# A change to a kernel

A Trainium2 kernel in raw Bass. Each change is traced through the code before it is run; then its result is given, and at the end why.

## The inputs

From the reference program:

~~~python
kernel_name = 'mk_conv_seq_d4_conv_nchw256_d85dd5'
~~~

The reference program's inputs, by name, type and shape:

~~~text
x: float32 [1, 256, 64, 64]
L0_conv_Wf: float32 [256, 256]
L0_conv_Wg: float32 [256, 256]
L0_conv_Wh: float32 [256, 256]
L0_conv_Wv: float32 [256, 256]
L0_conv_Wm: float32 [256, 256]
L1_conv_wq: float32 [32, 256]
L1_conv_bq: float32 [32]
L1_conv_wk: float32 [32, 256]
L1_conv_bk: float32 [32]
L1_conv_wv: float32 [256, 256]
L1_conv_bv: float32 [256]
L1_conv_gamma: float32 [1]
L2_conv_Wq: float32 [256, 256]
L2_conv_bq: float32 [256]
L2_conv_Wk: float32 [256, 256]
L2_conv_bk: float32 [256]
L2_conv_Wv: float32 [256, 256]
L2_conv_bv: float32 [256]
L2_conv_Wo: float32 [256, 256]
L2_conv_bo: float32 [256]
L3_conv_g_w: float32 [128, 256]
L3_conv_g_b: float32 [128]
L3_conv_theta_w: float32 [128, 256]
L3_conv_theta_b: float32 [128]
L3_conv_phi_w: float32 [128, 256]
L3_conv_phi_b: float32 [128]
L3_conv_W_w: float32 [256, 128]
L3_conv_W_b: float32 [256]
~~~

## The kernel

This version passes the check below.

~~~python
import concourse.bass as bass
from concourse import mybir
from contextlib import ExitStack
F32 = mybir.dt.float32
F32R = mybir.dt.float32r
ALU = mybir.AluOpType
ACT = mybir.ActivationFunctionType
AX = mybir.AxisListType
C, T, P = 256, 4096, 128
CH = C // P
LB = 512
NB = T // LB
NC = T // P
GRID = 16
RING = 8
STACK32 = dict(q_parts=((0, 0, 0), (0, 32, 1), (0, 64, 0)), k_parts=((0, 0, 0), (0, 32, 0), (0, 64, 1)),
               products=((0, 0, 96),), shift=(0, 96), shift_product=0, k_slots=1, q_slots=1)
STACK64 = dict(q_parts=((0, 0, 0), (0, 64, 1), (1, 0, 0)), k_parts=((0, 0, 0), (0, 64, 0), (1, 0, 1)),
               products=((0, 0, 128), (1, 1, 64)), shift=(1, 64), shift_product=1, k_slots=2, q_slots=2)
STACK128 = dict(q_parts=((0, 0, 0), (1, 0, 1)), k_parts=((0, 0, 0), (1, 0, 1)),
                products=((0, 0, 128), (0, 1, 128), (1, 0, 128)), shift=(2, 0), shift_product=None,
                k_slots=2, q_slots=2)
PE_GROUPS = (1, 3, 5, 7)
NOT_PE = tuple(c for c in range(NC) if c // 4 not in PE_GROUPS)
EVEN = tuple(range(0, NC, 2))
LAYERS = (
    dict(heads=8, dq=32, dv=32, scale=32 ** -0.5, pe_groups=PE_GROUPS, pool_chunks=NOT_PE, **STACK32),
    dict(heads=1, dq=32, dv=256, scale=1.0, pe_groups=(), pool_chunks=EVEN, **STACK32),
    dict(heads=4, dq=64, dv=64, scale=64 ** -0.5, pe_groups=(), pool_chunks=EVEN, **STACK64),
    dict(heads=1, dq=128, dv=128, scale=1.0, pe_groups=(), pool_chunks=EVEN, **STACK128),
)
B_L1_QK, B_L1_V, B_GAMMA, B_L2_Q, B_L2_K, B_L2_V, B_L2_O = 0, 1, 3, 4, 6, 8, 10
B_L3_Q, B_L3_K, B_L3_V, B_L3_O, B_ZERO, B_COLS = 12, 13, 14, 15, 17, 18
K_IDENT, K_ONES, K_SUM32, K_SUM64, K_COLS = 0, P, 2 * P, 2 * P + 32, 2 * P + 96
def wait_count(eng, sem, value):
    if isinstance(value, int) and value <= 0:
        return
    eng.wait_ge(sem, value)
class Memory:
    def __init__(self, nc, ctx):
        def sb(name, shape, dt=F32):
            return ctx.enter_context(nc.sbuf_tensor(name, shape, dt))
        self.x = sb("x", [P, CH, T])
        self.qk = sb("qk", [P, 27 * 1024], F32R)
        self.v = sb("v", [P, 8192])
        self.probs = sb("probs", [P, RING, LB])
        self.sums = sb("sums", [P, 2, 2, LB])
        self.total = sb("total", [P, LB])
        self.z = sb("z", [P, 2, LB])
        self.recip = sb("recip", [P, LB])
        self.bias = sb("bias", [P, B_COLS])
        self.const = sb("const", [P, K_COLS])
        self.rowmax = sb("rowmax", [P, 4, NB])
        self.negmax = sb("negmax", [P, 4])
        self.shift = sb("shift", [P, 4, 2])
        self.ones2 = sb("ones2", [2, P], F32R)
        self.psum = [ctx.enter_context(nc.psum_tensor(f"bank{i}", [P, 2, LB], F32)) for i in range(4)]
        def dram(name, shape, dt):
            return nc.dram_tensor(name, shape, dt, kind="Internal").ap()
        self.q_dram = dram("q_dram", (2, C, T), F32)
        self.k_dram = dram("k_dram", (2, C, T), F32)
        self.v_dram = dram("v_dram", (T, C), F32)
        self.z_dram = dram("z_dram", (C, T), F32)
    def bank(self, i):
        return self.psum[i // 2][:, i % 2, :]
def load_phase(nc, sem, m, x, bias, const):
    loaded = sem("inputs_loaded")
    with nc.Block() as block:
        @block.sync
        def _(sp):
            for half in range(CH):
                sp.dma_start(m.x[:, half, :], x[half * P:(half + 1) * P, :]).then_inc(loaded, 16)
            sp.dma_start(m.bias[:, :], bias).then_inc(loaded, 16)
            sp.dma_start(m.const[:, :], const).then_inc(loaded, 16)
            sp.wait_ge(loaded, 64)
def weights_view(m, cols):
    return m.probs[:, :, :].rearrange("p a b -> p (a b)")[:, 0:CH * cols].rearrange("p (k n) -> p k n", k=CH)
def passes(eng, trips, body):
    body(0)
    if trips > 1:
        with eng.Fori(1, trips) as trip:
            body(trip)
def project_phase(nc, sem, m, layer, w):
    cfg = LAYERS[layer]
    cols = w.shape[1]
    wt = weights_view(m, cols)
    hi = [m.qk[:, s * LB:(s + 1) * LB] for s in range(4)]
    lo = [m.qk[:, (4 + s) * LB:(5 + s) * LB] for s in range(4)]
    vs = [m.v[:, s * LB:(s + 1) * LB] for s in range(4)]
    w_loaded = sem(f"w_loaded{layer}")
    qk_done, hi_done, lo_done = sem(f"qk_done{layer}"), sem(f"hi_done{layer}"), sem(f"lo_done{layer}")
    v_done, v_copied = sem(f"v_done{layer}"), sem(f"v_copied{layer}")
    qk_stored = [sem(f"qk_stored{layer}_{s}") for s in range(4)]
    v_stored = [sem(f"v_stored{layer}_{s}") for s in range(4)]
    groups, rows = ((2, P), (1, 64), (4, P), (2, P))[layer]
    trips, body = ((1, 32), (2, 4), (4, 8), (4, 4))[layer]
    trip_px = body // groups * LB
    stores = (4, 4, 2, 2)[layer]
    v_trips, v_body = (4, 4) if layer == 0 else (1, NC)
    v_col = (2 * C, 64, 2 * C, C)[layer]
    v_n = LB if layer == 0 else cfg["heads"] * cfg["dv"]
    def bias_of(i):
        col = (B_ZERO, B_L1_QK, B_L2_Q + i % groups, B_L3_Q + i % groups)[layer]
        return m.bias[0:rows, col:col + 1]
    with nc.Block() as block:
        @block.tensor
        def _(pe):
            pe.wait_ge(w_loaded, 16 * CH)
            def qk_tiles(trip):
                for i in range(body):
                    wait_count(pe, lo_done, trip * body + i - 3)
                    for k in range(CH):
                        if layer == 0:
                            lhs, rhs = m.x[:, k, i * P:(i + 1) * P], wt[:, k, 0:LB]
                        else:
                            lhs = wt[:, k, i % groups * rows:(i % groups + 1) * rows]
                            rhs = m.x[:, k, bass.ds(trip * trip_px + i // groups * LB, LB)]
                        mm = nc.tensor.matmul(m.bank(i % 4)[0:rows, :], lhs, rhs, start=k == 0, stop=k == CH - 1)
                    mm.then_inc(qk_done, 1)
            def v_tiles(trip):
                for i in range(v_body):
                    wait_count(pe, v_copied, trip * v_body + i - 3)
                    for k in range(CH):
                        if layer == 0:
                            lhs = wt[:, k, v_col + i % CH * P:v_col + (i % CH + 1) * P]
                            rhs = m.x[:, k, bass.ds(trip * (2 * LB) + i // CH * LB, LB)]
                        else:
                            lhs, rhs = m.x[:, k, i * P:(i + 1) * P], wt[:, k, v_col:v_col + v_n]
                        mm = nc.tensor.matmul(m.bank(4 + i % 4)[:, 0:v_n], lhs, rhs, start=k == 0, stop=k == CH - 1)
                    mm.then_inc(v_done, 1)
            passes(pe, trips, qk_tiles)
            passes(pe, v_trips, v_tiles)
        @block.scalar
        def _(act):
            def round_hi(trip):
                for i in range(body):
                    act.wait_ge(qk_done, trip * body + i + 1)
                    wait_count(act, qk_stored[i % 4], (trip * (body // 4) + i // 4) * (16 * stores))
                    nc.scalar.activation(hi[i % 4][0:rows, :], m.bank(i % 4)[0:rows, :], ACT.Identity,
                                         bias=bias_of(i)).then_inc(hi_done, 1)
            passes(act, trips, round_hi)
        @block.vector
        def _(dve):
            def round_lo(trip):
                for i in range(body):
                    dve.wait_ge(hi_done, trip * body + i + 1)
                    nc.vector.scalar_tensor_tensor(out=lo[i % 4][0:rows, :], in0=m.bank(i % 4)[0:rows, :],
                                                   scalar=bias_of(i), in1=hi[i % 4][0:rows, :],
                                                   op0=ALU.add, op1=ALU.subtract).then_inc(lo_done, 1)
            def copy_v(trip):
                for i in range(v_body):
                    dve.wait_ge(v_done, trip * v_body + i + 1)
                    wait_count(dve, v_stored[i % 4], (trip * (v_body // 4) + i // 4) * 16)
                    nc.vector.tensor_copy(vs[i % 4][:, 0:v_n], m.bank(4 + i % 4)[:, 0:v_n]).then_inc(v_copied, 1)
            passes(dve, trips, round_lo)
            passes(dve, v_trips, copy_v)
        @block.sync
        def _(sp):
            for k in range(CH):
                sp.dma_start(wt[:, k, :], w[k * P:(k + 1) * P, :]).then_inc(w_loaded, 16)
            def store_qk(trip):
                for i in range(body):
                    sp.wait_ge(lo_done, trip * body + i + 1)
                    for part, tile in enumerate((hi[i % 4], lo[i % 4])):
                        if layer == 0:
                            at = (slice(i % 2 * P, (i % 2 + 1) * P), slice(i // 2 * C, (i // 2 + 1) * C))
                            moves = ((m.q_dram[part][at], tile[:, 0:C]), (m.k_dram[part][at], tile[:, C:2 * C]))
                        else:
                            px = bass.ds(trip * trip_px + i // groups * LB, LB)
                            if layer == 1:
                                moves = ((m.q_dram[part, 0:32, px], tile[0:32, :]), (m.k_dram[part, 0:32, px], tile[32:64, :]))
                            else:
                                g = i % groups
                                half = g % (groups // 2) * P
                                to = m.q_dram if g < groups // 2 else m.k_dram
                                moves = ((to[part, half:half + P, px], tile[:, :]),)
                        for dst, src in moves:
                            sp.dma_start(dst, src.bitcast(F32)).then_inc(qk_stored[i % 4], 16)
            v_tokens = m.v_dram.rearrange("(j h p) n -> h p j n", h=CH, p=P)
            def store_v(trip):
                for i in range(v_body):
                    sp.wait_ge(v_copied, trip * v_body + i + 1)
                    if layer == 0:
                        dst = v_tokens[i % CH][:, bass.ds(trip * 4 + i // CH * 2, 2), :]
                        src = vs[i % 4].rearrange("p (j n) -> p j n", j=2)
                    else:
                        dst, src = m.v_dram[i * P:(i + 1) * P, 0:v_n], vs[i % 4][:, 0:v_n]
                    sp.dma_start(dst, src).then_inc(v_stored[i % 4], 16)
            passes(sp, trips, store_qk)
            passes(sp, v_trips, store_v)
            for s in range(4):
                sp.wait_ge(qk_stored[s], trips * (body // 4) * 16 * stores)
                sp.wait_ge(v_stored[s], v_trips * (v_body // 4) * 16)
def attention_phase(nc, sem, m, layer):
    cfg = LAYERS[layer]
    H, dq, dv, products = cfg["heads"], cfg["dq"], cfg["dv"], cfg["products"]
    ks, qs = cfg["k_slots"], cfg["q_slots"]
    U = H * NB
    NT, per_row = 4 * T // LB, T // LB
    accs = -(-dv // P)
    width = min(dv, P)
    col_tiles = P // width
    shift_slot, shift_row = cfg["shift"]
    b_slots = max(qs, shift_slot + 1)
    n_q, n_k = len(cfg["q_parts"]), len(cfg["k_parts"])
    pool_chunks = cfg["pool_chunks"]
    pe_groups = cfg["pe_groups"]
    vec_chunks = tuple(c for c in range(NC) if c not in pool_chunks and c // 4 not in pe_groups)
    n_pool, n_vec = len(pool_chunks) - 1, max(len(vec_chunks) - 1, 0)
    group = col_tiles
    groups = NC // group
    FOLD_TILE, FOLD_AT = 13, 12
    fold_bank, shift_bank = m.bank(FOLD_TILE % 3), m.bank(3 + NC % 3)
    tiles_at = [[k for k in range(NT) if k * 29 // NT == c] for c in range(NC)]
    vec_at = [[j for j in range(n_vec) if min(vec_chunks[j + 1] + 2, NC - 1) == c] for c in range(NC)]
    at = 0
    def take(n):
        nonlocal at
        at += n
        return m.qk[:, at - n:at]
    k_still = take(ks * T).rearrange("p (s n) -> p s n", s=ks)
    k_move = take(2 * ks * T) if H > 1 else None
    q_still = take(qs * LB).rearrange("p (s n) -> p s n", s=qs)
    q_move = take(2 * b_slots * LB)
    v_head = m.v[:, 0:NC * dv].rearrange("p (c d) -> p c d", c=NC)
    rounded = m.shift[:, :, :].bitcast(F32R)
    def score_bank(c):
        return m.bank(3 + c % 3)
    def sum_step(chunks, engine, j):
        early, whole = m.sums[:, engine, 0, :], m.sums[:, engine, 1, :]
        n_early = len([c for c in chunks[1:] if c < FOLD_AT])
        before = m.probs[:, chunks[0] % RING, :] if j == 0 else early if j <= n_early else whole
        return early if j < n_early else whole, before, m.probs[:, chunks[j + 1] % RING, :]
    def moving_q(u, slot, r0, r1):
        return q_move[r0:r1, bass.ds(u % 2 * (b_slots * LB) + slot * LB, LB)]
    def moving_k(b, slot, rows, col):
        if H == 1:
            return k_still[0:rows, slot, col:col + LB]
        return k_move[0:rows, bass.ds(b // NB % 2 * (ks * T) + slot * T + col, LB)]
    def max_bank(k):
        return m.bank((k if k < FOLD_TILE else k + 1) % 3)
    pe_sum = m.bank(7)
    acc = [m.bank(6), m.bank(7)][0:accs]
    s = {n: sem(f"{n}{layer}") for n in (
        "ones_ready", "max_ready", "max_taken", "max_chained", "shift_ready", "shift_moved", "shift_copied",
        "scores_ready", "probs_ready", "values_done", "values_copied", "pool_summed", "vec_summed",
        "totals", "den_ready", "den_copied", "inverted", "z_ready", "z_stored", "k_moving_in", "q_moving_in")}
    q_still_in = [sem(f"q_still_in{layer}_{t}") for t in range(4)]
    k_still_in = [sem(f"k_still_in{layer}_{t}") for t in range(4)]
    v_in = [sem(f"v_in{layer}_{t}") for t in range(4)]
    def units(eng, unit):
        unit(0, True, False)
        with eng.Fori(1, U - 1) as u:
            unit(u, False, False)
        unit(U - 1, False, True)
    with nc.Block() as block:
        @block.tensor
        def _(pe):
            def max_tile(b, k):
                t, part = k // per_row, k % per_row
                if k == 0:
                    if H > 1:
                        pe.wait_ge(s["k_moving_in"], (b // NB + 1) * (16 * n_k))
                    elif isinstance(b, int) and b == 0:
                        for piece in range(4):
                            pe.wait_ge(k_still_in[piece], 16 * n_k)
                if part == 0:
                    pe.wait_ge(q_still_in[t], (b + 1) * (16 * n_q))
                if k == FOLD_TILE + 2:
                    wait_count(pe, s["den_copied"], b - 1)
                else:
                    wait_count(pe, s["max_taken"], b * NT + k - (1 if k in (FOLD_TILE, FOLD_TILE + 1) else 2))
                for i, (sk, sq, rows) in enumerate(products):
                    mm = nc.tensor.matmul(max_bank(k), q_still[0:rows, sq, t * P:(t + 1) * P],
                                          moving_k(b, sk, rows, part * LB), start=i == 0, stop=i == len(products) - 1)
                mm.then_inc(s["max_ready"], 1)
            def shift_rows(b):
                pe.wait_ge(s["shift_ready"], b + 1)
                wait_count(pe, s["probs_ready"], b * NC - 2)
                for t in range(4):
                    mm = nc.tensor.matmul(shift_bank[0:2, t * P:(t + 1) * P], m.shift[:, t, :],
                                          m.const[:, K_IDENT:K_IDENT + P], start=True, stop=True)
                mm.then_inc(s["shift_moved"], 1)
            def scores(u, c):
                if c == 0:
                    pe.wait_ge(s["shift_copied"], u + 1)
                    pe.wait_ge(s["q_moving_in"], (u + 1) * (16 * n_q))
                if c % 8 == 0:
                    pe.wait_ge(k_still_in[c // 8], (u // NB + 1) * (16 * n_k))
                if c != 2:
                    wait_count(pe, s["probs_ready"], u * NC + (c - 1 if c < 2 else c - 2))
                out = score_bank(c)
                for i, (sk, sq, rows) in enumerate(products):
                    rows += 2 * (i == cfg["shift_product"])
                    last = i == len(products) - 1 and cfg["shift_product"] is not None
                    mm = nc.tensor.matmul(out, k_still[0:rows, sk, c * P:(c + 1) * P], moving_q(u, sq, 0, rows),
                                          start=i == 0, stop=last)
                if cfg["shift_product"] is None:
                    mm = nc.tensor.matmul(out, m.ones2[:, :], moving_q(u, shift_slot, 0, 2), start=False, stop=True)
                mm.then_inc(s["scores_ready"], 1)
            def values(u, g):
                pe.wait_ge(s["probs_ready"], u * NC + group * (g + 1))
                if g == 0:
                    wait_count(pe, s["values_copied"], u)
                if g * group % 8 == 0:
                    pe.wait_ge(v_in[g * group // 8], (u // NB + 1) * 16)
                for c in range(group * g, group * (g + 1)):
                    r = c % group * width
                    for a in range(accs):
                        mm = nc.tensor.matmul(acc[a][r:r + width, :], v_head[:, c, a * P:a * P + width],
                                              m.probs[:, c % RING, :], start=c < group, stop=c >= NC - group)
                if g in pe_groups:
                    for c in range(group * g, group * (g + 1)):
                        r = c % group * width
                        mm = nc.tensor.matmul(pe_sum[r:r + width, :], m.const[:, K_SUM32:K_SUM32 + width],
                                              m.probs[:, c % RING, :], start=g == pe_groups[0], stop=g == pe_groups[-1])
                mm.then_inc(s["values_done"], 1)
            def denominators(u):
                pe.wait_ge(s["totals"], u + 1)
                pe.wait_ge(s["values_copied"], u + 1)
                if not (isinstance(u, int) and u >= U - 2):
                    pe.wait_ge(s["max_taken"], (u + 2) * NT + FOLD_TILE - 2)
                mm = nc.tensor.matmul(fold_bank[0:width, :], m.const[:, K_ONES:K_ONES + width], m.total[:, :],
                                      start=True, stop=True)
                if col_tiles > 1:
                    k = K_SUM32 if width == 32 else K_SUM64
                    mm = nc.tensor.matmul(fold_bank[width:2 * width, :], m.const[:, k:k + width], m.z[:, 0, :],
                                          start=True, stop=True)
                mm.then_inc(s["den_ready"], 1)
            def unit(u, first, last):
                for c in range(NC):
                    scores(u, c)
                    if not last:
                        for k in tiles_at[c]:
                            if k == FOLD_TILE and not first:
                                denominators(u - 1)
                            max_tile(u + 1, k)
                    elif c == FOLD_AT:
                        denominators(u - 1)
                    if c == NC - 1 and not last:
                        shift_rows(u + 1)
                    if (c + 1) % group == 0:
                        g = c // group
                        if g > 0:
                            values(u, g - 1)
                        elif not first:
                            values(u - 1, groups - 1)
            pe.wait_ge(s["ones_ready"], 1)
            for k in range(NT):
                max_tile(0, k)
            shift_rows(0)
            units(pe, unit)
            values(U - 1, groups - 1)
            denominators(U - 1)
        @block.scalar
        def _(act):
            def copy_shift(u):
                act.wait_ge(s["shift_moved"], u + 1)
                nc.scalar.activation(moving_q(u, shift_slot, shift_row, shift_row + 2), shift_bank[0:2, :],
                                     ACT.Copy).then_inc(s["shift_copied"], 1)
            def free_probs(u, c):
                if c % group == 0:
                    wait_count(act, s["values_done"], u * groups + (c - RING) // group + 1)
                before = c - RING
                uu = u if before >= 0 else u - 1
                before %= NC
                if before in pool_chunks:
                    wait_count(act, s["pool_summed"], uu * n_pool + max(pool_chunks.index(before), 1))
                elif before in vec_chunks:
                    wait_count(act, s["vec_summed"], uu * n_vec + max(vec_chunks.index(before), 1))
            def copy_values(u):
                act.wait_ge(s["values_done"], (u + 1) * groups)
                wait_count(act, s["z_stored"], u * (16 * accs))
                for a in range(accs):
                    op = nc.scalar.activation(m.z[:, a, :], acc[a], ACT.Copy)
                if pe_groups:
                    wait_count(act, s["totals"], u)
                    op = nc.scalar.activation(m.sums[:, 1, 1, :], pe_sum, ACT.Copy)
                op.then_inc(s["values_copied"], 1)
            def copy_denominators(u):
                act.wait_ge(s["den_ready"], u + 1)
                wait_count(act, s["z_ready"], u)
                op = nc.scalar.activation(m.recip[0:width, :], fold_bank[0:width, :], ACT.Copy)
                if col_tiles > 1:
                    op = nc.scalar.activation(m.z[0:width, 0, :], fold_bank[width:2 * width, :], ACT.Copy)
                op.then_inc(s["den_copied"], 1)
            def store_z(u):
                act.wait_ge(s["z_ready"], u + 1)
                for a in range(accs):
                    act.dma_start(m.z_dram[bass.ds(u // NB * dv + a * P, width), bass.ds(u % NB * LB, LB)],
                                  m.z[0:width, a, :]).then_inc(s["z_stored"], 16)
            def unit(u, first, last):
                for c in range(NC):
                    act.wait_ge(s["scores_ready"], u * NC + c + 1)
                    free_probs(u, c)
                    nc.scalar.activation(m.probs[:, c % RING, :], score_bank(c), ACT.Exp,
                                         scale=cfg["scale"]).then_inc(s["probs_ready"], 1)
                    if c == group - 1 and not first:
                        copy_values(u - 1)
                    if c == FOLD_AT and not first:
                        copy_denominators(u - 1)
                    if c == 24 and not first:
                        store_z(u - 1)
                if not last:
                    copy_shift(u + 1)
            copy_shift(0)
            units(act, unit)
            copy_values(U - 1)
            copy_denominators(U - 1)
            store_z(U - 1)
            act.wait_ge(s["z_stored"], U * 16 * accs)
        @block.vector
        def _(dve):
            def take_max(b, k):
                dve.wait_ge(s["max_ready"], b * NT + k + 1)
                if k == 0:
                    wait_count(dve, s["shift_ready"], b)
                nc.vector.reduce_max(m.rowmax[:, k // per_row, k % per_row:k % per_row + 1], max_bank(k),
                                     AX.X).then_inc(s["max_taken"], 1)
            def make_shift(b):
                dve.wait_ge(s["max_taken"], (b + 1) * NT)
                nc.vector.reduce_max(m.negmax[:, :], m.rowmax[:, :, :], AX.X).then_inc(s["max_chained"], 1)
                dve.wait_ge(s["max_chained"], b * 2 + 1)
                wait_count(dve, s["shift_moved"], b)
                nc.vector.tensor_scalar(rounded[:, :, 0], m.negmax[:, :], -1.0, None,
                                        ALU.mult).then_inc(s["max_chained"], 1)
                dve.wait_ge(s["max_chained"], b * 2 + 2)
                nc.vector.scalar_tensor_tensor(out=rounded[:, :, 1], in0=m.negmax[:, :], scalar=-1.0,
                                               in1=m.shift[:, :, 0], op0=ALU.mult,
                                               op1=ALU.subtract).then_inc(s["shift_ready"], 1)
            def add(u, j):
                out, before, tile_in = sum_step(vec_chunks, 1, j)
                dve.wait_ge(s["probs_ready"], u * NC + vec_chunks[j + 1] + 1)
                wait_count(dve, s["vec_summed"], u * n_vec + j)
                wait_count(dve, s["totals"], u if vec_chunks[j + 1] >= FOLD_AT else 0)
                nc.vector.tensor_tensor(out, before, tile_in, ALU.add).then_inc(s["vec_summed"], 1)
            def invert(u, piece):
                dve.wait_ge(s["den_copied"], u + 1)
                part = m.recip[0:width, piece * P:(piece + 1) * P]
                nc.vector.reciprocal(part, part).then_inc(s["inverted"], 1)
            def unit(u, first, last):
                for c in range(NC):
                    if not last:
                        for k in tiles_at[c]:
                            take_max(u + 1, k)
                            if k == NT - 1:
                                make_shift(u + 1)
                    for j in vec_at[c]:
                        add(u, j)
                    if FOLD_AT + 2 <= c < FOLD_AT + 6 and not first:
                        invert(u - 1, c - FOLD_AT - 2)
            for k in range(NT):
                take_max(0, k)
            make_shift(0)
            units(dve, unit)
            for piece in range(4):
                invert(U - 1, piece)
        @block.gpsimd
        def _(pool):
            if cfg["shift_product"] is None:
                nc.gpsimd.memset(m.ones2[:, :].bitcast(F32), 1.0).then_inc(s["ones_ready"], 1)
            else:
                nc.gpsimd.memset(k_still[shift_row:shift_row + 2, shift_slot, :].bitcast(F32), 1.0).then_inc(s["ones_ready"], 1)
            def add(u, j):
                out, before, tile_in = sum_step(pool_chunks, 0, j)
                pool.wait_ge(s["probs_ready"], u * NC + pool_chunks[j + 1] + 1)
                wait_count(pool, s["pool_summed"], u * n_pool + j)
                if pool_chunks[j + 1] >= FOLD_AT:
                    wait_count(pool, s["totals"], u)
                nc.gpsimd.tensor_tensor(out, before, tile_in, ALU.add).then_inc(s["pool_summed"], 1)
            def add_engines(u):
                pool.wait_ge(s["pool_summed"], (u + 1) * n_pool)
                if pe_groups:
                    pool.wait_ge(s["values_copied"], u + 1)
                else:
                    pool.wait_ge(s["vec_summed"], (u + 1) * n_vec)
                wait_count(pool, s["den_ready"], u)
                nc.gpsimd.tensor_tensor(m.total[:, :], m.sums[:, 0, 1, :], m.sums[:, 1, 1, :],
                                        ALU.add).then_inc(s["totals"], 1)
            def normalise(u):
                pool.wait_ge(s["inverted"], 4 * (u + 1))
                for a in range(accs):
                    op = nc.gpsimd.tensor_tensor(m.z[0:width, a, :], m.z[0:width, a, :], m.recip[0:width, :], ALU.mult)
                op.then_inc(s["z_ready"], 1)
            def unit(u, first, last):
                for j in range(n_pool):
                    if not first:
                        if pool_chunks[j] <= 5 < pool_chunks[j + 1]:
                            add_engines(u - 1)
                        if pool_chunks[j] <= FOLD_AT + 6 < pool_chunks[j + 1]:
                            normalise(u - 1)
                    add(u, j)
            units(pool, unit)
            add_engines(U - 1)
            normalise(U - 1)
        @block.sync
        def _(sp):
            def load_q(dst, part, b, first_token, n, done):
                sp.dma_start(dst.bitcast(F32), m.q_dram[part, bass.ds(b // NB * dq, dq),
                                           bass.ds(b % NB * LB + first_token, n)]).then_inc(done, 16)
            def load_q_still(b, t):
                wait_count(sp, s["max_ready"], (b - 1) * NT + (t + 1) * per_row)
                for slot, r, part in cfg["q_parts"]:
                    load_q(q_still[r:r + dq, slot, t * P:(t + 1) * P], part, b, t * P, P, q_still_in[t])
            def load_q_moving(b):
                wait_count(sp, s["scores_ready"], (b - 1) * NC + 1)
                for slot, r, part in cfg["q_parts"]:
                    load_q(moving_q(b, slot, r, r + dq), part, b, 0, LB, s["q_moving_in"])
            def load_k_moving(h):
                wait_count(sp, s["max_ready"], (h - 1) * (NB * NT) + 1)
                for slot, r, part in cfg["k_parts"]:
                    sp.dma_start(k_move[r:r + dq, bass.ds(h % 2 * (ks * T) + slot * T, T)].bitcast(F32),
                                 m.k_dram[part, bass.ds(h * dq, dq), :]).then_inc(s["k_moving_in"], 16)
            def load_piece(h, t):
                wait_count(sp, s["values_done"], h * (NB * groups) + ((t + 1) * (groups // 4) - groups))
                for slot, r, part in cfg["k_parts"]:
                    sp.dma_start(k_still[r:r + dq, slot, t * 8 * P:(t + 1) * 8 * P].bitcast(F32),
                                 m.k_dram[part, bass.ds(h * dq, dq), t * 8 * P:(t + 1) * 8 * P]).then_inc(k_still_in[t], 16)
                src = m.v_dram.rearrange("(c p) d -> p c d", p=P)[:, t * 8:(t + 1) * 8, bass.ds(h * dv, dv)]
                sp.dma_start(v_head[:, t * 8:(t + 1) * 8, :], src).then_inc(v_in[t], 16)
            def unit(u, moving, still, next_head):
                if moving:
                    load_q_moving(u + 1)
                for t in range(4):
                    if still:
                        load_q_still(u + 2, t)
                    if next_head is not None:
                        load_piece(next_head, t)
            for t in range(4):
                load_q_still(0, t)
            if H > 1:
                load_k_moving(0)
            for t in range(4):
                load_piece(0, t)
            load_q_moving(0)
            for t in range(4):
                load_q_still(1, t)
            if H > 1:
                with sp.Fori(0, H - 1) as h:
                    load_k_moving(h + 1)
                    with sp.Fori(0, NB - 1) as n:
                        unit(h * NB + n, True, True, None)
                    unit(h * NB + NB - 1, True, True, h + 1)
            with sp.Fori((H - 1) * NB, U - 2) as u:
                unit(u, True, True, None)
            unit(U - 2, True, False, None)
def finish_phase(nc, sem, m, layer, w, out):
    wt = None
    if w is not None:
        kh = w.shape[0] // P
        wt = m.probs[:, :, :].rearrange("p a b -> p (a b)")[:, 0:kh * w.shape[1]].rearrange("p (k n) -> p k n", k=kh)
    zh = 1 if layer == 3 else CH
    z_in = [m.v[:, i * 2 * LB:(i + 1) * 2 * LB].rearrange("p (k n) -> p k n", k=2) for i in range(2)]
    y = [m.v[:, (i + 2) * 2 * LB:(i + 3) * 2 * LB].rearrange("p (k n) -> p k n", k=2) for i in range(2)]
    w_in, z_loaded = sem(f"fw_in{layer}"), [sem(f"z_loaded{layer}_{i}") for i in range(2)]
    mixed, y_ready = sem(f"mixed{layer}"), sem(f"y_ready{layer}")
    z_used = mixed if layer == 0 else y_ready
    conv_done, x_done, stored = sem(f"conv_done{layer}"), sem(f"x_done{layer}"), sem(f"stored{layer}")
    mix_w, conv_w = (0, C) if layer == 0 else (None, 0)
    def block_of(pair, i):
        return pair * 2 + i
    def x_of(n):
        if layer == 0:
            return [m.x[:, k, :].rearrange("p (c j) -> p j c", j=GRID)[:, bass.ds(n * 2, 2), :] for k in range(CH)]
        return [m.x[:, k, bass.ds(n * LB, LB)] for k in range(CH)]
    with nc.Block() as block:
        @block.sync
        def _(sp):
            if w is not None:
                for k in range(kh):
                    sp.dma_start(wt[:, k, :], w[k * P:(k + 1) * P, :]).then_inc(w_in, 16)
            def pair(p):
                for i in range(2):
                    n = block_of(p, i)
                    wait_count(sp, z_used, n - 1)
                    for k in range(zh):
                        sp.dma_start(z_in[i][:, k, :], m.z_dram[k * P:(k + 1) * P, bass.ds(n * LB, LB)]).then_inc(z_loaded[i], 16)
            passes(sp, NB // 2, pair)
            if layer == 3:
                for n in range(NB):
                    sp.wait_ge(x_done, n + 1)
                    sp.dma_start(out.rearrange("(k p) n -> p k n", p=P)[:, :, n * LB:(n + 1) * LB],
                                 m.x[:, :, n * LB:(n + 1) * LB]).then_inc(stored, 16)
                sp.wait_ge(stored, 16 * NB)
        if layer != 1:
            @block.tensor
            def _(pe):
                pe.wait_ge(w_in, 16 * kh)
                def pair(p):
                    for i in range(2):
                        n = block_of(p, i)
                        if layer == 0:
                            pe.wait_ge(z_loaded[i], (p + 1) * (16 * zh))
                            wait_count(pe, y_ready, n - 1)
                            for o in range(CH):
                                for k in range(CH):
                                    mm = nc.tensor.matmul(m.psum[2 * i][:, o, :], wt[:, k, mix_w + o * P:mix_w + (o + 1) * P],
                                                          z_in[i][:, k, :], start=k == 0, stop=k == CH - 1)
                            mm.then_inc(mixed, 1)
                        pe.wait_ge(y_ready, n + 1)
                        wait_count(pe, x_done, n - 1)
                        for o in range(CH):
                            for k in range(zh):
                                mm = nc.tensor.matmul(m.psum[2 * i + 1][:, o, :], wt[:, k, conv_w + o * P:conv_w + (o + 1) * P],
                                                      y[i][:, k, :], start=k == 0, stop=k == zh - 1)
                        mm.then_inc(conv_done, 1)
                passes(pe, NB // 2, pair)
            @block.scalar
            def _(act):
                def pair(p):
                    for i in range(2):
                        n = block_of(p, i)
                        wait_count(act, conv_done, n - 1)
                        if layer == 0:
                            act.wait_ge(mixed, n + 1)
                            op = nc.scalar.activation(y[i], m.psum[2 * i][:, :, :], ACT.Copy)
                            op.then_inc(y_ready, 1)
                        else:
                            act.wait_ge(z_loaded[i], (p + 1) * (16 * zh))
                            col = {2: B_L2_V, 3: B_L3_V}[layer]
                            for k in range(zh):
                                op = nc.scalar.activation(y[i][:, k, :], z_in[i][:, k, :], ACT.Identity,
                                                          bias=m.bias[:, col + k:col + k + 1])
                            op.then_inc(y_ready, 1)
                passes(act, NB // 2, pair)
        @block.vector
        def _(dve):
            def pair(p):
                for i in range(2):
                    n = block_of(p, i)
                    if layer == 1:
                        dve.wait_ge(z_loaded[i], (p + 1) * (16 * zh))
                        wait_count(dve, x_done, n - 1)
                        for k in range(CH):
                            op = nc.vector.tensor_scalar(y[i][:, k, :], z_in[i][:, k, :], m.bias[:, B_L1_V + k:B_L1_V + k + 1],
                                                         m.bias[:, B_GAMMA:B_GAMMA + 1], ALU.add, ALU.mult)
                        op.then_inc(y_ready, 1)
                        dve.wait_ge(y_ready, n + 1)
                    else:
                        dve.wait_ge(conv_done, n + 1)
                    for k, xk in enumerate(x_of(n)):
                        if layer == 0:
                            op = nc.vector.tensor_tensor(xk, m.psum[2 * i + 1][:, k, :].rearrange("p (j c) -> p j c", j=2),
                                                         xk, ALU.add)
                        elif layer == 1:
                            op = nc.vector.tensor_tensor(xk, y[i][:, k, :], xk, ALU.add)
                        else:
                            col = {2: B_L2_O, 3: B_L3_O}[layer] + k
                            op = nc.vector.scalar_tensor_tensor(out=xk, in0=m.psum[2 * i + 1][:, k, :],
                                                                scalar=m.bias[:, col:col + 1], in1=xk,
                                                                op0=ALU.add, op1=ALU.add)
                    op.then_inc(x_done, 1)
            passes(dve, NB // 2, pair)
def build(nc, x, bias, const, proj0, proj1, proj2, proj3, fin0, fin2, fin3, out):
    with ExitStack() as ctx:
        m = Memory(nc, ctx)
        held = []
        def sem(name):
            held.append(nc.alloc_semaphore(name=name))
            return held[-1]
        load_phase(nc, sem, m, x, bias, const)
        for layer, (proj, fin) in enumerate(((proj0, fin0), (proj1, None), (proj2, fin2), (proj3, fin3))):
            project_phase(nc, sem, m, layer, proj)
            attention_phase(nc, sem, m, layer)
            finish_phase(nc, sem, m, layer, fin, out)
            nc.clear_and_free_semaphores(held)
            nc.all_engine_barrier()
            held.clear()
def _bias_table(np, i):
    table = np.zeros((P, B_COLS), np.float32)
    table[0:32, B_L1_QK] = i["L1_conv_bk"]
    table[32:64, B_L1_QK] = i["L1_conv_bq"]
    table[:, B_GAMMA] = i["L1_conv_gamma"][0]
    for col, name in ((B_L1_V, "L1_conv_bv"), (B_L2_Q, "L2_conv_bq"), (B_L2_K, "L2_conv_bk"), (B_L2_V, "L2_conv_bv"),
                      (B_L2_O, "L2_conv_bo"), (B_L3_O, "L3_conv_W_b")):
        table[:, col:col + 2] = i[name].reshape(2, P).T
    for col, name in ((B_L3_Q, "L3_conv_theta_b"), (B_L3_K, "L3_conv_phi_b"), (B_L3_V, "L3_conv_g_b")):
        table[:, col] = i[name]
    return table
def _const_table(np):
    eye = np.eye(P, dtype=np.float32)
    sum32 = np.tile(np.eye(32, dtype=np.float32), (4, 1))
    sum64 = np.tile(np.eye(64, dtype=np.float32), (2, 1))
    return np.concatenate([eye, np.ones((P, P), np.float32), sum32, sum64], axis=1)
def kernel(**inputs):
    import numpy as np
    import concourse.bacc as bacc
    from concourse.bass_utils import run_bass_kernel_spmd
    i = {k: np.asarray(v) for k, v in inputs.items()}
    def side_by_side(*names):
        return np.ascontiguousarray(np.concatenate([i[n].T for n in names], axis=1))
    arrays = {
        "x": np.ascontiguousarray(i["x"].reshape(C, T)),
        "bias": _bias_table(np, i),
        "const": _const_table(np),
        "proj0": side_by_side("L0_conv_Wf", "L0_conv_Wg", "L0_conv_Wh"),
        "proj1": side_by_side("L1_conv_wk", "L1_conv_wq", "L1_conv_wv"),
        "proj2": side_by_side("L2_conv_Wq", "L2_conv_Wk", "L2_conv_Wv"),
        "proj3": side_by_side("L3_conv_theta_w", "L3_conv_phi_w", "L3_conv_g_w"),
        "fin0": side_by_side("L0_conv_Wm", "L0_conv_Wv"),
        "fin2": side_by_side("L2_conv_Wo"),
        "fin3": side_by_side("L3_conv_W_w"),
    }
    nc = bacc.Bacc("TRN2", target_bir_lowering=False, num_devices=1)
    args = {n: nc.dram_tensor(f"in_{n}", a.shape, F32, kind="ExternalInput").ap() for n, a in arrays.items()}
    out = nc.dram_tensor("out_x", (C, T), F32, kind="ExternalOutput").ap()
    build(nc, out=out, **args)
    r = run_bass_kernel_spmd(nc, [{f"in_{n}": a for n, a in arrays.items()}], core_ids=[0])
    return r.results[0]["out_x"].reshape(1, C, 64, 64)
~~~

## The check

Each version is built for the chip and then run in the instruction-level simulator with its race detector on. The run must end, and the outputs must be finite and agree with the reference within bounds. A version can fail by a data race, a semaphore race, a deadlock, NaN or inf, wrong values, a read of memory that it has not written, or a refusal by the build. The simulator fills memory that was never written with NaN and refuses most reads of bytes that still belong to an earlier tile. The race detector takes semaphore waits and drains, with what follows from them, as order. Queue order serves between TensorE's matmuls and transposes, except in the row-tile case below; on another engine it does not order a compute instruction's write after an earlier compute instruction's read, whatever the distance. It also counts as data races, when nothing orders them, two engines on one PSUM bank and 32-partition quadrant, reads included; two matmuls from different row tiles of one tiling mode into one bank and quadrant; and two Pool instructions in which different Q7 cores both read or both write the same 16 partitions, the cores being counted from each operand's start partition. A wait on an engine's compute instruction covers its earlier compute instructions. Most reads of SBUF or PSUM bytes last written under another tensor's name are refused, padding included.

## Change 1, to the kernel above

~~~diff
--- before.py
+++ after.py
@@ -209,7 +209,9 @@
     n_pool, n_vec = len(pool_chunks) - 1, max(len(vec_chunks) - 1, 0)
     group = col_tiles
     groups = NC // group
-    FOLD_TILE, FOLD_AT = 13, 12
+    FOLD_TILE, FOLD_AT, INVERT_AT = 13, 11, (14, 17, 20, 23)
+    ADD_AT = 7
+    copy_at = {1: 0, 2: 2, 4: 4}[group]
     fold_bank, shift_bank = m.bank(FOLD_TILE % 3), m.bank(3 + NC % 3)
     tiles_at = [[k for k in range(NT) if k * 29 // NT == c] for c in range(NC)]
     vec_at = [[j for j in range(n_vec) if min(vec_chunks[j + 1] + 2, NC - 1) == c] for c in range(NC)]
@@ -243,7 +245,7 @@
     acc = [m.bank(6), m.bank(7)][0:accs]
     s = {n: sem(f"{n}{layer}") for n in (
         "ones_ready", "max_ready", "max_taken", "max_chained", "shift_ready", "shift_moved", "shift_copied",
-        "scores_ready", "probs_ready", "values_done", "values_copied", "pool_summed", "vec_summed",
+        "scores_ready", "probs_ready", "values_done", "values_copied", "pe_summed", "sum_copied", "pool_summed", "vec_summed",
         "totals", "den_ready", "den_copied", "inverted", "z_ready", "z_stored", "k_moving_in", "q_moving_in")}
     q_still_in = [sem(f"q_still_in{layer}_{t}") for t in range(4)]
     k_still_in = [sem(f"k_still_in{layer}_{t}") for t in range(4)]
@@ -309,12 +311,15 @@
                     for a in range(accs):
                         mm = nc.tensor.matmul(acc[a][r:r + width, :], v_head[:, c, a * P:a * P + width],
                                               m.probs[:, c % RING, :], start=c < group, stop=c >= NC - group)
-                if g in pe_groups:
-                    for c in range(group * g, group * (g + 1)):
-                        r = c % group * width
-                        mm = nc.tensor.matmul(pe_sum[r:r + width, :], m.const[:, K_SUM32:K_SUM32 + width],
-                                              m.probs[:, c % RING, :], start=g == pe_groups[0], stop=g == pe_groups[-1])
                 mm.then_inc(s["values_done"], 1)
+            def sum_probs(u, g):
+                if g == pe_groups[0]:
+                    wait_count(pe, s["sum_copied"], u)
+                for c in range(group * g, group * (g + 1)):
+                    r = c % group * width
+                    mm = nc.tensor.matmul(pe_sum[r:r + width, :], m.const[:, K_SUM32:K_SUM32 + width],
+                                          m.probs[:, c % RING, :], start=g == pe_groups[0], stop=g == pe_groups[-1])
+                mm.then_inc(s["pe_summed"], 1)
             def denominators(u):
                 pe.wait_ge(s["totals"], u + 1)
                 pe.wait_ge(s["values_copied"], u + 1)
@@ -329,7 +334,8 @@
                 mm.then_inc(s["den_ready"], 1)
             def unit(u, first, last):
                 for c in range(NC):
-                    scores(u, c)
+                    if c > 0:
+                        scores(u, c)
                     if not last:
                         for k in tiles_at[c]:
                             if k == FOLD_TILE and not first:
@@ -337,6 +343,8 @@
                             max_tile(u + 1, k)
                     elif c == FOLD_AT:
                         denominators(u - 1)
+                    if c == 0:
+                        scores(u, c)
                     if c == NC - 1 and not last:
                         shift_rows(u + 1)
                     if (c + 1) % group == 0:
@@ -345,12 +353,20 @@
                             values(u, g - 1)
                         elif not first:
                             values(u - 1, groups - 1)
+                    if c % 4 == 0 and c > 4 and c // 4 - 2 in pe_groups:
+                        sum_probs(u, c // 4 - 2)
+                    if c in (0, 4) and c // 4 + 6 in pe_groups and not first:
+                        sum_probs(u - 1, c // 4 + 6)
             pe.wait_ge(s["ones_ready"], 1)
             for k in range(NT):
                 max_tile(0, k)
             shift_rows(0)
             units(pe, unit)
+            if pe_groups and pe_groups[-2] == 6:
+                sum_probs(U - 1, 6)
             values(U - 1, groups - 1)
+            if pe_groups and pe_groups[-1] == 7:
+                sum_probs(U - 1, 7)
             denominators(U - 1)
         @block.scalar
         def _(act):
@@ -366,17 +382,20 @@
                 before %= NC
                 if before in pool_chunks:
                     wait_count(act, s["pool_summed"], uu * n_pool + max(pool_chunks.index(before), 1))
-                elif before in vec_chunks:
+                elif before // 4 in pe_groups:
+                    wait_count(act, s["pe_summed"], uu * len(pe_groups) + pe_groups.index(before // 4) + 1)
+                else:
                     wait_count(act, s["vec_summed"], uu * n_vec + max(vec_chunks.index(before), 1))
             def copy_values(u):
                 act.wait_ge(s["values_done"], (u + 1) * groups)
                 wait_count(act, s["z_stored"], u * (16 * accs))
                 for a in range(accs):
                     op = nc.scalar.activation(m.z[:, a, :], acc[a], ACT.Copy)
-                if pe_groups:
-                    wait_count(act, s["totals"], u)
-                    op = nc.scalar.activation(m.sums[:, 1, 1, :], pe_sum, ACT.Copy)
                 op.then_inc(s["values_copied"], 1)
+            def copy_sum(u):
+                act.wait_ge(s["pe_summed"], (u + 1) * len(pe_groups))
+                wait_count(act, s["totals"], u)
+                nc.scalar.activation(m.sums[:, 1, 1, :], pe_sum, ACT.Copy).then_inc(s["sum_copied"], 1)
             def copy_denominators(u):
                 act.wait_ge(s["den_ready"], u + 1)
                 wait_count(act, s["z_ready"], u)
@@ -395,17 +414,21 @@
                     free_probs(u, c)
                     nc.scalar.activation(m.probs[:, c % RING, :], score_bank(c), ACT.Exp,
                                          scale=cfg["scale"]).then_inc(s["probs_ready"], 1)
-                    if c == group - 1 and not first:
+                    if c == copy_at and not first:
                         copy_values(u - 1)
+                    if c == 6 and pe_groups and not first:
+                        copy_sum(u - 1)
                     if c == FOLD_AT and not first:
                         copy_denominators(u - 1)
-                    if c == 24 and not first:
+                    if c == 30 and not first:
                         store_z(u - 1)
                 if not last:
                     copy_shift(u + 1)
             copy_shift(0)
             units(act, unit)
             copy_values(U - 1)
+            if pe_groups:
+                copy_sum(U - 1)
             copy_denominators(U - 1)
             store_z(U - 1)
             act.wait_ge(s["z_stored"], U * 16 * accs)
@@ -447,8 +470,8 @@
                                 make_shift(u + 1)
                     for j in vec_at[c]:
                         add(u, j)
-                    if FOLD_AT + 2 <= c < FOLD_AT + 6 and not first:
-                        invert(u - 1, c - FOLD_AT - 2)
+                    if c in INVERT_AT and not first:
+                        invert(u - 1, INVERT_AT.index(c))
             for k in range(NT):
                 take_max(0, k)
             make_shift(0)
@@ -471,7 +494,7 @@
             def add_engines(u):
                 pool.wait_ge(s["pool_summed"], (u + 1) * n_pool)
                 if pe_groups:
-                    pool.wait_ge(s["values_copied"], u + 1)
+                    pool.wait_ge(s["sum_copied"], u + 1)
                 else:
                     pool.wait_ge(s["vec_summed"], (u + 1) * n_vec)
                 wait_count(pool, s["den_ready"], u)
@@ -485,9 +508,9 @@
             def unit(u, first, last):
                 for j in range(n_pool):
                     if not first:
-                        if pool_chunks[j] <= 5 < pool_chunks[j + 1]:
+                        if pool_chunks[j] <= ADD_AT < pool_chunks[j + 1]:
                             add_engines(u - 1)
-                        if pool_chunks[j] <= FOLD_AT + 6 < pool_chunks[j + 1]:
+                        if pool_chunks[j] <= 24 < pool_chunks[j + 1]:
                             normalise(u - 1)
                     add(u, j)
             units(pool, unit)
~~~

### Trace

1. Hunks in order.
- Constants: `FOLD_AT` 12→11, `INVERT_AT` (14,17,20,23), `ADD_AT` 7, `copy_at` 0/2/4.
- New semaphores `pe_summed` and `sum_copied`.
- `values`: the `pe_sum` (bank 7) matmuls move to `sum_probs`, which reads the `probs` ring.
- PE `unit`: `scores(u, 0)` moves behind the tiles of c=0; `sum_probs` calls are added, also in the epilogue.
- ACT: `free_probs` waits on `pe_summed`; `copy_sum` is split from `copy_values`; `store_z` moves 24→30.
- DVE: inverts are spaced out. Pool: `sum_copied` wait, add at 7, normalise at 24.

2. Parameters. Layer 0: width 32, group 4, groups 8, U=64, PE groups 1,3,5,7, pool chunks 0-3, 8-11, 16-19, 24-27, n_pool 15, no vec chunks. Layers 1 and 3 have group 1, layer 2 group 2; all three have even pool chunks, odd vec chunks, n_pool = n_vec = 15. Semaphores in layer 0 now total 1+13+35+8 = 57, against the 256 on the core, of which some are reserved.

3. Is each PE group summed once, after its probs exist? `c // 4 - 2 in pe_groups` fires at c=12 (1), 20 (3), 28 (5). `c // 4 + 6` fires at c=4 for group 7 of u-1; c=0 gives 6, not in the tuple. The epilogue handles `sum_probs(U - 1, 7)`, and `pe_groups[-2]` is 5, so the other line is off. At c=12 the preceding `scores(u,12)` waited probs_ready u*32+10, covering chunks 4-7. At c=4, u*32+2 covers unit u-1 entirely. In the epilogue, `values(U-1,7)` waits for U*32. All reads are covered.

4. Can ACT overwrite a slot before `sum_probs` reads it? c=4..7: before = 28..31, wait `uu*4+3+1` = 4u, exactly group 7 of u-1. c=12..15: 4u+1; c=20: 4u+2; c=28: 4u+3. Each matches the emission order. In unit 0, c=4 gives -4+4 = 0 and is skipped, correctly. The values matmuls reading the same slots stay guarded: c=12 waits values_done 8u+2, meaning `values(u,1)`, issued at c=11. In layers 1-3 `pe_groups` is empty, so the `else` takes odd chunks, all in `vec_chunks`; `.index` cannot fail.

5. Do these waits form a cycle? ACT c=4 needs `scores(u,4)` and `sum_probs(u-1,7)`; PE issues both at c=4 with only probs_ready u*32+2 and max tiles in front. ACT c=12 needs `sum_probs(u,1)`, which waits sum_copied u, met by `copy_sum(u-1)` at ACT c=6, which needs pe_summed 4u from PE c=4 and totals u-1 from the unit before. No cycle.

6. Bank 7. PE restarts it at group 1 with `start=g == pe_groups[0]`; the four chunks write different quadrants, so no start clears another's partial. The last read is `copy_sum(u-1)`, and `wait_count(pe, s["sum_copied"], u)` comes before the restart. `values` writes bank 6 in layer 0, so `copy_values` and `sum_probs` touch different banks. In layer 1 bank 7 is acc[1], guarded by values_copied.

7. `copy_sum` destination `sums[:,1,1,:]`: pool read it in `add_engines(u-1)`; `wait_count(act, s["totals"], u)` orders the overwrite. Pool then waits `sum_copied`, u+1, before its read. For the last unit, `copy_sum(U-1)` waits pe_summed 4U, total of four per unit times 64 = 256. The counts agree.

8. `copy_at`. Layer 0: PE issues `values(u-1,7)` at c=3 and `values(u,0)` at c=7; ACT copies after exp 4. Layer 2: values(u-1,15) at c=1, values(u,0) at c=3, which waits values_copied u; ACT copies after exp 2, needing scores(2). Layers 1, 3: at c=0 PE issues tiles, scores(0), values(u-1,31); ACT copies after exp 0, and values(u,0) is at c=1. All three groups can progress.

9. Does moving `scores(u,0)` behind tiles 0 and 1 deadlock? Tile 0 of b=u+1 waits max_taken 32b-2 and tile 1 32b-1, taken in DVE's preceding unit. q_still for u+1 comes from SP unit u-1, which waits scores_ready (u-1)*32+1 and max_ready u*32+8(t+1), both met in PE unit u-1. k_move for the next head is loaded at the head's start, eight units ahead of the need; its preceding `load_piece(h,3)` needs values that finish at c=group-1 of the head's first unit. `load_q_moving(u+1)` waits for scores(u,0), not needed by tiles 0 or 1. Closed. Banks 0 and 1 are disjoint from score banks 3-5; bank 3's wait u*32-1 still covers chunk 30.

10. `FOLD_AT` 11 against tile 13: 13*29//32 = 11, so PE's `denominators(u-1)` sits at c=11, and ACT copies after exp 11. Fold bank is 1; its tile 10 is covered by max_taken (u+1)*32+11. Tile 15 reuses bank 1 at c=13 and waits den_copied u, produced at ACT c=11. Tile 13 uses bank 2 after 12 taken; tile 14 bank 0 after 13. In the last unit `elif c == FOLD_AT` issues it at c=11, and the preceding shift already required all maxima.

11. Early/whole split. Even pool: chunks below 11 after the first are 2..10, n_early 5; chunk 12 writes whole and waits totals u. Layer 0 pool: 1,2,3,8,9,10, n_early 6; chunk 11 writes whole with the same wait. DVE: 3,5,7,9, n_early 4; chunk 11, at DVE c=13, waits totals. `add_engines(u-1)` runs once before chunk 8 in either list (6≤7<8, 3≤7<8), ahead of pool's own totals wait. It needs previous-unit sums, den_ready u-1 and, in layer 0, ACT c=6. PE c=11 waits totals u; pool can get there since chunk 6 or 3 needs only early exps.

Early buffer reuse: j=0 waits for all sums of the preceding unit, including the read at j=n_early.

12. Inverts wait den_copied u at DVE c=14, after ACT c=11; the fourth is at c=23. Pool's normalise stands before chunk 26 or 25 (24≤24), once per unit, waiting inverted 4u. ACT c=30 frees chunk 22, whose sum precedes normalise (layer 0: group 5, at PE c=28), then `store_z` waits z_ready u. Pool never waits for ACT beyond chunk 24 before normalise. No cycle.

13. `z` and `recip`: `copy_denominators(u-1)` waits z_ready u-1, so normalise(u-2) has read recip. `copy_values(u-1)` waits z_stored (u-1)*16*accs, full multiples, so the later store at c=30 merely delays it; per the Trainium skill's DMA page the full increment means all data landed. PE reads z between values_copied and den_ready, and ACT rewrites it after den_ready. Next-phase weight loads into `probs` come after copy_sum has waited for the final `sum_probs`.

14. Weighing. No fault was met in any place. The riskiest new access is the delayed read of ring slots 4-7 by `sum_probs(u-1, 7)` in the next unit, closed by `wait_count(act, s["pe_summed"], uu * len(pe_groups) + ...)`, with bank 7 reuse closed by `wait_count(pe, s["sum_copied"], u)`. The sums regroup only the chunk-11 addition placement, leaving values as before. The forecast is a pass.

Verdict before the run: it passes the check (chance of passing: 93 in 100).

### Result

The version passed the check.

## Why change 1 passed

A near version deadlocked:

~~~text
DeadlockException: Deadlock detected!
simulate(): machine quiescent with 25 timeline(s) still parked — deadlock:
  Core 0: PE waits for ACT, ACT waits for PE.
  The program has branches, so an instruction said to be still to come may never run.
  Core 0: PE is stuck at I-1169 (Matmult, kernel.py:276): den_copied0 (Sem132) is 0 and must be >= 1. ACT I-1730 (Activation, kernel.py:404) would add 1, but comes 3 instructions after I-1726, where ACT is stuck; 2 more instructions would add to it.
  Core 0: ACT is stuck at I-1726 (Activation, kernel.py:415): pe_summed0 (Sem126) is 4 and must be >= 5. PE I-1074 (Matmult, kernel.py:320) ad
~~~

From that version to this one:

~~~diff
--- before.py
+++ after.py
@@ -210,5 +210,5 @@
     group = col_tiles
     groups = NC // group
-    FOLD_TILE, FOLD_AT, INVERT_AT = 13, 12, (14, 17, 20, 23)
+    FOLD_TILE, FOLD_AT, INVERT_AT = 13, 11, (14, 17, 20, 23)
     ADD_AT = 7
     copy_at = {1: 0, 2: 2, 4: 4}[group]
@@ -354,7 +354,7 @@
                         elif not first:
                             values(u - 1, groups - 1)
-                    if c % 4 == 1 and c > 5 and c // 4 - 2 in pe_groups:
+                    if c % 4 == 0 and c > 4 and c // 4 - 2 in pe_groups:
                         sum_probs(u, c // 4 - 2)
-                    if c in (1, 5) and c // 4 + 6 in pe_groups and not first:
+                    if c in (0, 4) and c // 4 + 6 in pe_groups and not first:
                         sum_probs(u - 1, c // 4 + 6)
             pe.wait_ge(s["ones_ready"], 1)
~~~

The tight place is unit 1 of layer 0, where tile 15 of block 2 and the exp of chunk 12 could wait on each other. Tile 15 falls at c=13 (15*29//32) and waits `den_copied` 1, from `copy_denominators(0)`. Exp 12 reuses chunk 4's slot, so `free_probs` waits `pe_summed` 1*4+0+1 = 5, from `sum_probs(1, 1)`.

The near version emitted that sum at c=13, behind tile 15, and copied the denominators after exp 12. Its message shows both ends: PE I-1169 with `den_copied0` at 0 and needing 1, ACT I-1726 with `pe_summed0` at 4 and needing 5. The increment of `den_copied0`, I-1730, comes 3 instructions after I-1726.

Here `if c % 4 == 0 and c > 4 and c // 4 - 2 in pe_groups:` puts the sum at c=12, in front of tile 15. `FOLD_AT` 11 puts the denominators' copy after exp 11, in front of the blocked wait; PE issues `denominators(0)` before tile 13, also at c=11. By the code each edit alone would open this cycle (not run). The deciding rule is the one the message shows: an engine held at a wait cannot reach later instructions on its own queue. The ring stays safe because ACT still waits `pe_summed` before overwriting a summed slot.

On a chip. No chip run of this version is shown, and a pass in the simulator leaves that open.

The trace in hindsight. The forecast was right. Steps 3, 4 and 10 together hold the deciding facts: `pe_summed` 4u+1 at exp 12, the sum at PE c=12, and `den_copied` made at ACT c=11 but needed at PE c=13. The trace never joined these into the possible cycle between tile 15 and exp 12; step 5 closed its question without tile 15.

Step 2 is false in "1+13+35+8 = 57": `project_phase` makes 14 semaphores, so the total is 58, still below the 256 on the core, of which some are reserved. Step 9 is false in "eight units ahead of the need": for h of 1 or more, `load_k_moving(h+1)` can issue in PE unit 8h, after its c=3, and is needed in unit 8h+7, seven ahead in layer 0.

The result settles the doubts about deadlock, ring reuse and bank 7 for the simulator's run.

To carry over. When a ring slot's release moves to a later-issued instruction, place that instruction and every wait in front of it on its engine against the waits of the engine that reuses the slot, and look for a copy queued behind the blocked reuse.
